# A change to a kernel

A Trainium2 kernel in raw Bass. Each change is traced through the code before it is run; then its result is given, and at the end why.

## The inputs

The reference program's inputs, by name, type and shape:

~~~text
x: float32 [100000, 64]
src: int32 [50000]
dst: int32 [50000]
edge_attr_64: float32 [50000, 64]
L0_gnn_W1: float32 [64, 64]
L0_gnn_b1: float32 [64]
L0_gnn_W2: float32 [64, 64]
L0_gnn_b2: float32 [64]
L1_gnn_deg_hist: int32 [32]
L1_gnn_W_e: float32 [64, 64]
L1_gnn_b_e: float32 [64]
L1_gnn_W_pre: float32 [192, 64]
L1_gnn_b_pre: float32 [64]
L1_gnn_W_post: float32 [832, 64]
L1_gnn_b_post: float32 [64]
L1_gnn_W_lin: float32 [64, 64]
L1_gnn_b_lin: float32 [64]
~~~

## The kernel

This version passes the check below. Parts that the changes do not touch are left out, as marked.

~~~python
import concourse.bass as bass
from concourse import mybir
from contextlib import ExitStack
F32, F16, BF16 = mybir.dt.float32, mybir.dt.float16, mybir.dt.bfloat16
I32, U32 = mybir.dt.int32, mybir.dt.uint32
ALU = mybir.AluOpType
ACT = mybir.ActivationFunctionType
AX = mybir.AxisListType.X
N, E, D, P = 100000, 50000, 64, 128
TILES = 4
GROUP = TILES * P
GROUPS = -(-E // GROUP)
# ... lines 13 to 19 left out
EP = GROUPS * GROUP
TAIL = (E - (GROUPS - 1) * GROUP) // TILES
DTAIL = (N - (2 * GROUPS - 1) * GROUP) // TILES
DEFAULT = EP
FAR = 1 << 20
# ... lines 25 to 29 left out
EPS = 1e-5
SYNC_WEIGHTS = 14
BINS = 32
assert GROUPS % SLOTS == 2 and 0 < DTAIL <= P and (E - (GROUPS - 1) * GROUP) % TILES == 0
def need(eng, sem, value):
    if not isinstance(value, int) or value > 0:
# ... lines 36 to 42 left out
        self.base, self.k = turn * self.n + self.start, 0
    def link(self, ins):
        ins.then_inc(self.sem, 1)
        self.k += 1
        self.eng.wait_ge(self.sem, self.base + self.k)
# ... lines 48 to 59 left out
def before(i, s, n=1):
    back = -((s - n) // SLOTS)
    if isinstance(i, int) and i < back:
        return None
    return (i - back if back else i), (s - n) % SLOTS
def following(i, s):
    if isinstance(i, int) and (i, s) == LAST:
# ... lines 67 to 71 left out
def late(i, s):
    return isinstance(i, int) and SLOTS * i + s >= GROUPS - SLOTS
def uses(s):
    return len(range(s, GROUPS, SLOTS))
def gnn(nc, x, src, dst, edge_attr, W1, b1, W2, b2, deg_hist, W_e, b_e, W_pre, b_pre,
        W_post, b_post, W_lin, b_lin, out):
    with ExitStack() as ctx:
        def sb(name, shape, dt=F32):
            return ctx.enter_context(nc.sbuf_tensor(name, shape, dt))
        def sem(name):
            return ctx.enter_context(nc.semaphore(name))
        def each_slot(name):
            return [sem(f"{name}_{s}") for s in range(SLOTS)]
        hop1 = nc.dram_tensor("hop1", (EP + 1, D), F32).ap()
        hop2 = nc.dram_tensor("hop2", (EP + 1, D), F32).ap()
        xboth_d = nc.dram_tensor("xboth_d", (GROUPS * P, 2 * TILES * D), F32).ap()
        slots_d = nc.dram_tensor("slots_d", (EP, 1), I32).ap()
        masks_d = nc.dram_tensor("masks_d", (1, 2 * EP), BF16).ap()
        sidx_d = nc.dram_tensor("sidx_d", (EP, 1), I32).ap()
        rec_d = nc.dram_tensor("rec_d", (EP, 5), I32).ap()
        low512_d = nc.dram_tensor("low512_d", (1, EP), F16).ap()
        frec_d = nc.dram_tensor("frec_d", (EP, 3), F32).ap()
# ... lines 94 to 100 stand in the diff
        part_i = sb("part_i", [R, GROUP], I32)
        rec_all = sb("rec_all", [R, GROUP, 5], I32)
        low512_all = sb("low512_all", [R, GROUP], F16)
        frec_all = sb("frec_all", [R, GROUP, 3])
        ends = sb("ends", [1, 2, P])
        first_idx = sb("first_idx", [P, 2, SLOTS, TILES], I32)
        carry = sb("carry", [1, R + 1])
        carry_col = sb("carry_col", [R, 1])
        upper = sb("upper", [P, P])
        iota_hi = sb("iota_hi", [P, COLS], F16)
        row_of = sb("row_of", [P, CHUNKS])
        hot_lo = [sb(f"hot_lo{k}", [P, P], F16) for k in range(TILES)]
# ... lines 113 to 118 left out
        eps_col = sb("eps_col", [P, 1])
        one_col = sb("one_col", [P, 1])
        sign = sb("sign", [P, 1])
        w1 = sb("w1", [D + 1, D])
        w2 = sb("w2", [D + 1, D])
        b1row = sb("b1row", [1, D])
        b1relu = sb("b1relu", [1, D])
        b2all = sb("b2all", [P, D])
        we = sb("we", [D, D])
        wcat = sb("wcat", [P, 2, D])
        wpd = sb("wpd", [D, D])
        wpdT = sb("wpdT", [D, D])
        weT = sb("weT", [D, P])
        be_col = sb("be_col", [D, 1])
        wpe2 = sb("wpe2", [D, 2, D])
        bpre2 = sb("bpre2", [P, 1])
        bias2 = sb("bias2", [P, 1])
        sbias2 = sb("sbias2", [P, 1])
        wlin = sb("wlin", [D, D])
        wpx = sb("wpx", [D, D])
        wpxT = sb("wpxT", [D, D])
        wps = sb("wps", [P, 6, D])
        wpsT = sb("wpsT", [D, 6, P])
        wsh = sb("wsh", [D, 3, 3, D])
        wsum = sb("wsum", [D, 3, D])
        wshT = sb("wshT", [D, 3, D])
        wshTx = sb("wshTx", [D, D])
        bpost_col = sb("bpost_col", [D, 1])
        blin_row = sb("blin_row", [1, D])
        brow = sb("brow", [1, 3, D])
        crow = sb("crow", [1, D])
        bias_top = sb("bias_top", [P, 1])
        wext = sb("wext", [P, 2, D])
        browc = sb("browc", [1, 3 * D])
        f_ms = sb("f_ms", [P, 3 * D])
        f_xn = sb("f_xn", [P, 3 * D])
        f_h = sb("f_h", [D + 1, 3 * D])
        w_dense = sb("w_dense", [D + 1, D])
        hist_i = sb("hist_i", [P, BINS], I32)
        hist = sb("hist", [P, BINS])
        bins = sb("bins", [P, BINS])
        logb = sb("logb", [P, BINS])
        hl = sb("hl", [P, BINS])
        avg = sb("avg", [P, 8])
        coef = sb("coef", [P, 3])
        two_col = sb("two_col", [P, 2])
        ps = ctx.enter_context(nc.psum_tensor("ps", [P, 8, 512], F32))
        s_init = sem("constants_set")
# ... lines 167 to 169 left out
        s_ld = sem("edges_loaded")
        s_wld = sem("weights_loaded")
        s_iota = sem("positions_set")
        s_dv = sem("setup_vector")
        s_pe = sem("setup_products")
        s_ac = sem("setup_scalar")
# ... lines 176 to 178 left out
        s_def = sem("defaults_stored")
        s_wrow = sem("weight_rows_moved")
# ... lines 181 to 183 left out
        L = []
        for layer in (1, 2):
            n = lambda t: f"{t}{layer}"
            b = {}
            b["rec"] = [sb(n(f"rec{s}_"), [P, TILES, 5], I32) for s in range(SLOTS)]
            b["xd"] = [sb(n(f"xd{s}_"), [P, HALF, D]) for s in range(SLOTS)]
            if layer == 2:
                b["slots"] = [sb(n(f"slots{s}_"), [P, TILES], I32) for s in range(SLOTS)]
                b["low512"] = [sb(n(f"low512{s}_"), [P, GROUP], F16) for s in range(SLOTS)]
            b["keep"] = [sb(n(f"kp{s}_"), [D, GROUP], BF16) for s in range(SLOTS)]
# ... lines 194 to 200 left out
            b["S"] = [sb(n(f"S{s}_"), [D + 1, GROUP]) for s in range(2)]
# ... lines 202 to 208 left out
            for t in ("rows_read", "squared", "std_ready", "h_ready", "transposed",
                      "dT_ready", "scanned", "hop_product", "dense_product", "hop_ready", "dense_ready",
                      "hot_ready", "counted" if layer == 1 else "looked_up"):
# ... lines 212 to 218 left out
        c["slots"] = [sb(f"slots3{s}", [P, TILES], I32) for s in range(SLOTS)]
        c["sidx"] = [sb(f"sidx3{s}", [P, TILES], I32) for s in range(SLOTS)]
# ... lines 221 to 231 left out
        c["r2"], c["r1"] = big[0:4], big[4:6]
        c["catT"], c["msT"] = big[10:12]
# ... lines 234 to 240 left out
        slot_i, slot_hi, slot_lo = rank.bitcast(I32), filled.bitcast(I32), incl.bitcast(I32)
# ... lines 242 to 251 left out
        def grp(ap, i, s, rows=P):
            if isinstance(i, int):
                r0 = (SLOTS * i + s) * GROUP
                return ap[r0:r0 + rows * TILES].rearrange("(p k) f -> p (k f)", k=TILES)
            return ap[bass.ds(i * (SLOTS * GROUP) + s * GROUP, rows * TILES)].rearrange("(p k) f -> p (k f)", k=TILES)
        def last(i, s):
            return isinstance(i, int) and (i, s) == LAST
        def dense_rows(ap, layer, i, s):
            full = not (layer == 2 and last(i, s))
            rows = P if full else DTAIL
            off = (layer - 1) * GROUPS * GROUP
            if isinstance(i, int):
                r0 = off + (SLOTS * i + s) * GROUP
                v = ap[r0:r0 + rows * TILES]
            else:
                v = ap[bass.ds(i * (SLOTS * GROUP) + s * GROUP + off, rows * TILES)]
            return v.rearrange("(p k) f -> p (k f)", k=TILES), rows
        def spread_row(ap, i, s, parts, n=GROUP, step=GROUP):
            if isinstance(i, int):
                at = (SLOTS * i + s) * step
                v = ap[:, at:at + n]
            else:
                v = ap[:, bass.ds(i * (SLOTS * step) + s * step, n)]
            return v.to_broadcast([parts, n])
        def both(i, s, lo, hi):
            if isinstance(i, int):
                v = xboth_d[(SLOTS * i + s) * P:(SLOTS * i + s + 1) * P]
            else:
                v = xboth_d[bass.ds(i * (SLOTS * P) + s * P, P)]
            return v[:, lo * D:hi * D]
        col = lambda v: v.rearrange("(p o) -> p o", o=1)
        row = lambda v: v.rearrange("(o f) -> o f", o=1)
# ... lines 284 to 298 stand in the diff
                  (we[:, :], W_e), (be_col[:, :], col(b_e)),
                  (wcat[0:D, :, :], twice(W_pre[D:2 * D, :])), (wpd[:, :], W_pre[0:D, :]),
                  (wpe2[:, :, :], twice(W_pre[2 * D:3 * D, :])), (bpre2[0:D, :], col(b_pre)), (bpre2[D:P, :], col(b_pre)),
                  (wlin[:, :], W_lin), (wpx[:, :], W_post[0:D, :]), (bpost_col[:, :], col(b_post)),
                  (blin_row[:, :], row(b_lin)), (hist_i[:, :], row(deg_hist).to_broadcast([P, BINS]))]
        MEAN, MIN, MAX, STD = range(4)
        post = W_post[D:13 * D, :].rearrange("(j a f) c -> a f j c", j=3, a=4)
        for q, (a0, a1) in enumerate(((MEAN, STD), (MAX, MIN))):
            wloads += [(wps[0:D, 3 * q:3 * q + 3, :], post[a0]), (wps[D:P, 3 * q:3 * q + 3, :], post[a1])]
        for a in (MEAN, MIN, MAX):
            wloads.append((wsh[:, :, a, :], post[a]))
        @block.sync
        def _(sp):
            def hold(sem, value):
                need(sp, sem, value)
                settle(sp)
            with nc.allow_non_contiguous_dma(reason="four edges on each partition, columns of a bias"):
# ... lines 316 to 322 stand in the diff
                    sp.dma_start(d, v).then_inc(s_wld, 16)
            sp.wait_ge(s_recready, 1)
            flat2 = lambda v: v.rearrange("(r c) f -> r (c f)", c=GROUP)
            for d, v in ((masks_d.rearrange("o (r c) -> (o r) c", c=2 * GROUP),
                          masks_b[:, :, :].rearrange("r m c -> r (m c)")),
                         (flat2(sidx_d), sidx_all[:, :]),
                         (flat2(rec_d), rec_all[:, :, :].rearrange("r c f -> r (c f)")),
                         (low512_d.rearrange("o (r c) -> (o r) c", c=GROUP), low512_all[:, :])):
                sp.dma_start(d, v).then_inc(s_rec, 16)
            sp.wait_ge(s_rec, 64)
            b, q = L
            flat3 = lambda t: t.rearrange("p k f -> p (k f)")
            def record(b, i, s):
# ... lines 336 to 341 left out
                sp.dma_start(flat3(b["rec"][s][:, :, :]), grp(rec_d, i, s)).then_inc(b["idx_loaded"][s], 16)
            def inputs(b, i, s):
                layer = 1 if b is L[0] else 2
                hold(b["dense_ready"], (SLOTS * i + s) - SLOTS + 1)
                hold(b["scanned"], (SLOTS * i + s) - SLOTS + 1)
                v, r = dense_rows(x, layer, i, s)
                sp.dma_start(flat3(b["x8"][s][0:r, TILES:2 * TILES, :]), v).then_inc(b["inputs_loaded"][s], 16)
                sp.dma_start(b["keep"][s][:, :], spread_row(masks_d, i, s, D, GROUP, 2 * GROUP)).then_inc(
                    b["inputs_loaded"][s], 16)
            def save_rows(b, i, s):
                hold(b["rows_gathered"][s], TILES * 16 * (i + 1))
                hold(b["ends_gathered"][s], HALF * 16 * (i + 1))
                if b is L[0]:
                    sp.dma_start(both(i, s, 0, TILES), flat3(b["x8"][s][:, 0:TILES, :])).then_inc(
                        b["rows_saved"][s], 16)
                    sp.dma_start(both(i, s, TILES, TILES + HALF), flat3(b["xd"][s][:, :, :])).then_inc(
                        b["rows_saved"][s], 16)
                else:
                    sp.dma_start(grp(slots_d, i, s), b["slots"][s][:, :]).then_inc(b["rows_saved"][s], 16)
                    sp.dma_start(both(i, s, TILES + HALF, 2 * TILES), flat3(b["xd"][s][:, :, :])).then_inc(
                        b["rows_saved"][s], 16)
            def save_results(b, i, s):
# ... lines 364 to 367 left out
                sp.dma_start(v, flat3(b["o"][s][0:r, :, :])).then_inc(b["dense_stored"][s], 16)
                sp.dma_start(grp(hop1 if b is L[0] else hop2, i, s), flat3(b["z"][s][:, :, :])).then_inc(
# ... lines 370 to 378 left out
            def look(i, s):
                hold(q["hot_ready"], (SLOTS * i + s) - SLOTS + 1)
                sp.dma_start(q["low512"][s][:, :], spread_row(low512_d, i, s, P)).then_inc(q["idx_loaded"][s], 16)
                record(q, i, s)
            turns(sp, step1, 9, SAVE)
# ... lines 384 to 394 left out
            def step2(i, s):
                if not (isinstance(i, int) and i == 0):
# ... lines 397 to 399 left out
            turns(sp, step2, 9)
            after_last(lambda i, s: inputs(q, i, s), GATHER)
            sp.wait_ge(s_fready, 6)
            sp.dma_start(frec_d.rearrange("(r c) f -> r (c f)", c=GROUP),
                         frec_all[:, :, :].rearrange("r c f -> r (c f)")).then_inc(s_rec, 16)
            def slots3(i, s):
                hold(c["hop2_gathered"][s], 64 * i)
                sp.dma_start(c["slots"][s][:, :], grp(slots_d, i, s)).then_inc(c["idx_loaded"][s], 16)
            def early3(i, s):
                hold(c["summed"], (SLOTS * i + s) - SLOTS + 1)
                sp.dma_start(flat3(c["x8"][s][:, :, :]), both(i, s, 0, 2 * TILES)).then_inc(c["inputs_loaded"][s], 16)
                hold(c["scanned"], 2 * (SLOTS * i + s - SLOTS + 1))
                sp.dma_start(c["masks"][s][:, :, :].rearrange("p m c -> p (m c)"),
                             spread_row(masks_d, i, s, P, 2 * GROUP, 2 * GROUP)).then_inc(c["inputs_loaded"][s], 16)
            for s in range(SLOTS):
                sp.wait_ge(q["rows_saved"][s], 32)
# ... lines 416 to 420 left out
            for s in range(SLOTS):
                sp.wait_ge(b["rows_saved"][s], 32 * uses(s))
                sp.wait_ge(q["rows_saved"][s], 32 * uses(s))
            for s in range(SLOTS):
                early3(0, s)
            for s in range(SLOTS):
                sp.wait_ge(q["hop_stored"][s], 16 * uses(s))
            sp.wait_ge(s_rec, 80)
            def degrees(i, s):
                hold(c["out_ready"], (SLOTS * i + s) - SLOTS + 1)
                sp.dma_start(c["frec"][s][:, :, :].rearrange("p k f -> p (k f)"),
                             grp(frec_d, i, s)).then_inc(c["degrees_loaded"][s], 16)
            def targets(i, s):
                hold(c["out_stored"][s], 64 * i)
                sp.dma_start(c["sidx"][s][:, :], grp(sidx_d, i, s)).then_inc(c["target_loaded"][s], 16)
            def step3(i, s):
                if not (isinstance(i, int) and i == 0):
# ... lines 438 to 440 left out
                sp.dma_start(flat3(c["y8"][s][:, TILES:2 * TILES, :]), grp(hop2, i, s)).then_inc(c["inputs_loaded"][s], 16)
                hold(c["catT_done"], (SLOTS * i + s) - 1)
                rows = TAIL if last(i, s) else P
                sp.dma_start(c["cat"][s % 2][0:rows, :, D:2 * D],
                             grp(edge_attr, i, s, rows).rearrange("p (k f) -> p k f", f=D)).then_inc(
                                 c["inputs_loaded"][s], 16)
                if before(i, s, SCAN):
                    degrees(*before(i, s, SCAN))
                if before(i, s, FINISH):
                    targets(*before(i, s, FINISH))
            turns(sp, step3, 9)
            after_last(degrees, SCAN)
            after_last(targets, FINISH)
            for s in range(SLOTS):
                sp.wait_ge(c["out_stored"][s], 64 * uses(s))
        @block.gpsimd
# ... lines 457 to 463 stand in the diff
                               pattern=[[1, P]], channel_multiplier=-1).then_inc(s_ident, 1)
            pool.iota(iota_hi[:, :], pattern=[[1, COLS]], base=0, channel_multiplier=0,
                      allow_small_or_imprecise_dtypes=True).then_inc(s_iota, 1)
            pool.iota(row_of[:, :], pattern=[[P, CHUNKS]], base=0, channel_multiplier=1,
                      allow_small_or_imprecise_dtypes=True).then_inc(s_iota, 1)
            pool.iota(bins[:, :], pattern=[[1, BINS]], base=1, channel_multiplier=0,
                      allow_small_or_imprecise_dtypes=True).then_inc(s_iota, 1)
            def gather(dest, table, index, done):
                pool.indirect_dma_start(dest, None, table, bass.IndirectOffsetOnAxis(ap=index.bitcast(U32), axis=0)
                                        ).then_inc(done, 16)
            def scatter(table, index, source, done):
                pool.indirect_dma_start(table, bass.IndirectOffsetOnAxis(ap=index.bitcast(U32), axis=0), source,
                                        None, bounds_check=N - 1, oob_is_err=False).then_inc(done, 16)
            b, q = L
            def ends(b, i, s, at):
                for k in range(HALF):
                    index = first_idx[:, 1, s, at + k:at + k + 1] if isinstance(i, int) and i == 0 else (
                        b["rec"][s][:, at + k, 1:2])
                    gather(b["xd"][s][:, k, :], x, index, b["ends_gathered"][s])
            def step1(i, s):
                if isinstance(i, int) and i == 0:
# ... lines 485 to 490 left out
                for k in range(TILES):
                    index = first_idx[:, 0, s, k:k + 1] if isinstance(i, int) and i == 0 else b["rec"][s][:, k, 0:1]
                    gather(b["x8"][s][:, k, :], x, index, b["rows_gathered"][s])
                if not late(i, s):
                    ends(b, i, s, 0)
            turns(pool, step1, last=SLOTS)
            after_last(lambda i, s: ends(b, i, s, 0), SLOTS)
            for s in range(SLOTS):
                ends(q, 0, s, HALF)
            for s in range(SLOTS):
                pool.wait_ge(b["hop_stored"][s], 16 * uses(s))
            pool.wait_ge(s_def, 32)
            def rows2(i, s):
# ... lines 504 to 507 left out
                if not late(i, s) and not (isinstance(i, int) and i == 0):
                    ends(q, i, s, HALF)
                pool.wait_ge(q["slots_found"], SLOTS * i + s + 1)
                settle(pool)
                for k in range(TILES):
                    gather(q["x8"][s][:, k, :], hop1, q["slots"][s][:, k:k + 1], q["rows_gathered"][s])
            turns(pool, rows2, last=SLOTS)
            after_last(lambda i, s: ends(q, i, s, HALF), SLOTS)
# ... lines 516 to 527 left out
            def step3(i, s):
# ... lines 529 to 531 left out
                for k in range(TILES):
                    gather(c["y8"][s][:, k, :], hop2, c["slots"][s][:, k:k + 1], c["hop2_gathered"][s])
# ... lines 534 to 538 left out
        def _(pe):
            pe.wait_ge(s_ident, 2)
            pe.wait_ge(s_iota, 1)
            pe.wait_ge(s_wld, 16 * len(wloads))
# ... lines 543 to 551 left out
            ins.then_inc(s_pe, 1)
            pe.wait_ge(s_dv, 1)
            for j in range(3):
                mm(ps[0:D, 3, j * D:(j + 1) * D], wsum[:, j, :], wpdT[:, :])
            mm(ps[:, 4, 0:1], wpe2[:, :, :].rearrange("p a f -> p (a f)"), be_col[:, :])
            mm(ps[:, 4, 64:128], weT[:, :], wpe2[:, 0, :])
            for j in range(3):
                mm(ps[:, 5, j * D:(j + 1) * D], wpsT[:, j, :], wlin[:, :])
            for j in range(3):
                mm(ps[:, 6, j * D:(j + 1) * D], wpsT[:, 3 + j, :], wlin[:, :])
            mm(ps[0:1, 7, 0:D], bpost_col[:, :], wlin[:, :]).then_inc(s_pe, 1)
            pe.wait_ge(s_dv, 2)
            mm(ps[0:D, 0, 0:D], wshTx[:, :], wlin[:, :])
            for j in range(1, 3):
                mm(ps[0:D, 0, j * D:(j + 1) * D], wshT[:, j, :], wlin[:, :])
            mm(ps[0:D, 1, 0:D], wpxT[:, :], wlin[:, :])
            for j in range(3):
                mm(ps[0:1, 2, 0:D], coef[:, j:j + 1], f_ms[:, j * D:(j + 1) * D], start=j == 0, stop=j == 2)
            mm(ps[0:1, 6, 0:3 * D], bias_top[:, :], f_ms[:, :], stop=False)
            mm(ps[0:1, 6, 0:3 * D], sbias2[:, :], f_xn[:, :], start=False).then_inc(s_pe, 1)
            pe.wait_ge(s_dv, 3)
            T(ps[0:1, 3, 0:R], cnt[:, GROUP - 1:GROUP], ident[0:R, 0:R])
            T(ps[0:1, 4, 0:R], whole[:, GROUP - 1:GROUP], ident[0:R, 0:R]).then_inc(s_pe, 1)
            pe.wait_ge(s_dv, 4)
            T(ps[0:R, 5, 0:1], carry[0:1, 0:R], ident[0:1, 0:1]).then_inc(s_pe, 1)
            pe.wait_ge(s_dv, 5)
            pe.wait_ge(s_wrow, 32)
            def dense_product(b, i, s):
                g = SLOTS * i + s
                pe.wait_ge(b["dT_ready"], g + 1)
                need(pe, b["dense_ready"], g)
                for k in range(TILES):
                    ins = mm(b["pO"][:, k * D:(k + 1) * D], b["dT"][s % 2][:, k * P:(k + 1) * P], w_dense[:, :])
                ins.then_inc(b["dense_product"], 1)
            def transposes(b, i, s):
                g = SLOTS * i + s
                pe.wait_ge(b["h_ready"], g + 1)
                if b is L[1]:
                    pe.wait_ge(b["rows_gathered"][s], TILES * 16 * (i + 1))
                need(pe, b["dT_ready"], g)
                need(pe, b["scanned"], g - 1)
                settle(pe)
# ... lines 594 to 607 left out
            def count(i, s, tiles):
                g = SLOTS * i + s
                for k in tiles:
                    pe.wait_ge(L[0]["hot_ready"], TILES * g + k + 1)
                    for h in range(2):
                        ins = mm(pCount[:, h, :], hot_lo[k][:, :], hot_hi[k][:, h * BANK:(h + 1) * BANK],
                                 start=isinstance(i, int) and g + k == 0, stop=last(i, s) and k == TILES - 1)
# ... lines 615 to 639 left out
            for h in range(2):
                mm(ps[:, 6 + h, 0:BANK], upper[:, :], counts[:, h * BANK:(h + 1) * BANK])
                ins = mm(ps[:, 4 + h, 0:BANK], ones[:, 0:P], counts[:, h * BANK:(h + 1) * BANK])
# ... lines 643 to 670 left out
            def finals(i, s):
# ... lines 672 to 675 left out
                for k in range(TILES):
                    mm(pF[:, k, 0:3 * D], c["r2"][s][:, k:GROUP:TILES], f_xn[:, :], stop=False)
                    mm(pF[:, k, 0:D], ident[:, :], c["x2"][s][:, TILES + k, :], start=False, stop=False)
                    mm(pF[:, k, 0:3 * D], c["hdT"][s][:, k * P:(k + 1) * P], f_h[:, :], start=False, stop=False)
                    ins = mm(pF[:, k, 0:3 * D], c["msT"][:, k * P:(k + 1) * P], f_ms[:, :], start=False)
# ... lines 681 to 688 left out
            def step3(i, s):
# ... lines 690 to 707 left out
                pe.wait_ge(c["catT_ready"], g + 1)
                need(pe, c["scanned"], 2 * g)
                mm(pC[:, :], wcat[:, :, :].rearrange("p a f -> p (a f)"), c["catT"][:, :]).then_inc(c["msg_done"], 1)
                mm(pX[:, :], wext[:, :, :].rearrange("p a f -> p (a f)"), c["catT"][:, :]).then_inc(c["ext_done"], 1)
            turns(pe, step3, 9)
            finals(*divmod(GROUPS - 3, SLOTS))
            spread_transposes(*divmod(GROUPS - 2, SLOTS))
            back(*LAST)
            finals(*divmod(GROUPS - 2, SLOTS))
            spread_transposes(*LAST)
            finals(*LAST)
        @block.scalar
# ... lines 720 to 739 stand in the diff
                for k in range(lo, 2 * TILES):
                    ins = A(b["sq"][:, k, :], b["xc"][:, k, :], ACT.Square, accum_out=b["st"][:, 1, k:k + 1])
                ins.then_inc(b["squared"], 1)
                act.wait_ge(b["squared"], g + 1)
                A(b["st"][:, 2, lo:], b["st"][:, 1, lo:], ACT.Sqrt, bias=eps_col[:, :],
                  scale=1.0 / D).then_inc(b["std_ready"], 1)
                between()
            def roots(b, lo, g, between=None):
                act.wait_ge(b["rows_read"], g + 1)
                A(b["sq"][:, lo:, :], b["xc"][:, lo:, :], ACT.Square).then_inc(b["squared"], 1)
                if between:
                    between()
                act.wait_ge(b["sumsq_ready"], g + 1)
                A(b["st"][:, 2, lo:], b["st"][:, 1, lo:], ACT.Sqrt, bias=eps_col[:, :],
                  scale=1.0 / D).then_inc(b["std_ready"], 1)
            for layer in (1, 2):
                b = L[layer - 1]
                def stores(i, s):
                    g = SLOTS * i + s
                    act.wait_ge(b["hop_product"], g + 1)
                    need(act, b["hop_stored"][s], 16 * i)
                    A(flat3(b["z"][s][:, :, :]), b["pZ"][:, 0:TILES * D],
                      ACT.Relu if layer == 1 else ACT.Copy).then_inc(b["hop_ready"], 1)
# ... lines 763 to 768 stand in the diff
                    if layer == 2 and isinstance(i, int) and SLOTS * i + s == 2:
                        act.wait_ge(s_fready, 1)
                        A(logd[:, :], deg[:, :], ACT.Ln, bias=one_col[0:R, :]).then_inc(s_ac, 1)
                def evacuate(i, s):
                    g = SLOTS * i + s
                    act.wait_ge(b["transposed"], g + 1)
                    need(act, b["dense_product"], g - 1)
                    A(b["dT"][s % 2][0:D, :], b["pD"][0:D, :], ACT.Copy).then_inc(b["dT_ready"], 1)
                turns(act, step, 9)
                evacuate(*LAST)
                after_last(stores, RESULT + 1)
            def scaled(i, s):
# ... lines 781 to 816 left out
                    scaled(*before(i, s, SCAN))
                act.wait_ge(c["hdT_done"], g + 1)
                need(act, c["final_done"], g - SLOTS + 1)
                A(c["hdT"][s][0:D, :], pH[0:D, :], ACT.Copy).then_inc(c["hdT_ready"], 1)
            def rest(i, s):
                spread_root(i, s)
                spread_out(i, s)
            turns(act, step3, 9)
            sums_in(*LAST)
            rest(*divmod(GROUPS - 2, SLOTS))
            scaled(*LAST)
            rest(*LAST)
# ... lines 829 to 841 stand in the diff
            V.memset(coef[:, :], 0.0)
            V.memset(brow[:, :, :], 0.0)
            V.memset(bias_top[:, :], 0.0)
            for b in L:
                for s in range(2):
                    V.memset(b["dT"][s % 2][D:D + 1, :], 1.0)
                    V.memset(b["S"][s % 2][D:D + 1, :], 1.0)
            chain = Order(dve, s_wready, 0)
# ... lines 850 to 856 stand in the diff
            V.tensor_scalar(masks_b[:, 1, :], keep[:, :], -1.0, -LOW, ALU.add, ALU.mult)
            V.tensor_copy(rec_all[:, :, 0], srci[:, :])
            V.tensor_scalar(rec_all[:, :, 1], dsti[:, :], float(N - 1), None, ALU.min)
            V.scalar_tensor_tensor(sidx_all[:, :], same_next[:, :], float(FAR), dsti[:, :], ALU.mult, ALU.add)
            rec_f = rec_all[:, :, :].bitcast(F32)
            link(V.tensor_scalar(part_i[:, :], dsti[:, :], P - 1, None, ALU.bitwise_and))
            link(V.tensor_copy(rec_f[:, :, 2], part_i[:, :]))
            link(V.tensor_scalar(part_i[:, :], dsti[:, :], P.bit_length() - 1, None, ALU.logical_shift_right))
            link(V.tensor_copy(rec_f[:, :, 3], part_i[:, :]))
            link(V.tensor_scalar(part_i[:, :], srci[:, :], P * CHUNKS - 1, None, ALU.bitwise_and))
            link(V.tensor_copy(low512_all[:, :], part_i[:, :]))
# ... lines 868 to 923 stand in the diff
                    V.scalar_tensor_tensor(deg[:, :], whole[:, :], carry_col[:, :], cnt[:, :], ALU.mult,
                                           ALU.add).then_inc(s_fready, 1)
                elif n <= 4:
                    dve.wait_ge(s_fready, 1)
                    V.reciprocal(frec_all[:, part, 0], deg[:, part])
                elif n <= 8:
                    dve.wait_ge(s_ac, 4)
                    V.reciprocal(rlogd[:, part], logd[:, part]).then_inc(s_fready, 1)
                elif n == 9:
                    dve.wait_ge(s_fready, 5)
                    V.tensor_scalar(frec_all[:, :, 1], logd[:, :], avg[0:R, 4:5], None, ALU.mult)
                    V.tensor_scalar(frec_all[:, :, 2], rlogd[:, :], avg[0:R, 3:4], None, ALU.mult).then_inc(s_fready, 1)
            def wide(t, n):
                return t.rearrange("p (k o) -> p k o", o=1).to_broadcast([P, n, D])
            def moments(o, b, rows, lo, n, g, first=None, second=None):
                hi = lo + n
                o.link(V.tensor_reduce(b["st"][:, 0, lo:hi], rows, AX, ALU.add))
                need(dve, b["squared" if b is not c else "sumsq_ready"], g)
                V.scalar_tensor_tensor(b["xc"][:, lo:hi, :], wide(b["st"][:, 0, lo:hi], n), -1.0 / D, rows,
                                       ALU.mult, ALU.add).then_inc(b["rows_read"], 1)
                if first:
                    first()
                if b is c:
                    dve.wait_ge(b["squared"], g + 1)
                    V.tensor_reduce(b["st"][:, 1, lo:hi], b["sq"][:, lo:hi, :], AX, ALU.add).then_inc(
# ... lines 949 to 952 left out
                o.link(V.reciprocal(b["st"][:, 3, lo:hi], b["st"][:, 2, lo:hi]))
            def scan12(b, i, s):
# ... lines 955 to 960 left out
                V.tensor_tensor_scan(b["S"][s % 2][0:D, :], b["keep"][s][:, :], b["pT"][s % 2][0:D, :], state,
                                     ALU.mult, ALU.add).then_inc(b["scanned"], 1)
            def dense12(b, i, s):
# ... lines 964 to 966 left out
                V.tensor_tensor(b["o"][s][:, :, :], b["pO"][:, 0:TILES * D].rearrange("p (k f) -> p k f", f=D),
                                b["x8"][s][:, TILES:2 * TILES, :], ALU.add).then_inc(b["dense_ready"], 1)
            def biased(b, i, s):
                dve.wait_ge(b["inputs_loaded"][s], 32 * i + 32)
                dx = b["x8"][s][:, TILES:2 * TILES, :]
                V.tensor_tensor(dx, dx, b2all[:, :].rearrange("p (o f) -> p o f", o=1).to_broadcast([P, TILES, D]),
                                ALU.add).then_inc(biased_rows, 1)
# ... lines 974 to 991 left out
            def find(i, s):
# ... lines 993 to 999 left out
                need(dve, q["slots_found"], g)
                for k in range(TILES):
                    pick = V.scalar_tensor_tensor(pFound[:, k, 0:WIDE], iota_hi[:, 0:WIDE],
                                                  q["rec"][s][:, k, 4:5].bitcast(F32), pFound[:, k, 0:WIDE],
                                                  ALU.is_equal, ALU.mult, accum_out=slot_f[:, k:k + 1])
                fo.link(pick)
                V.tensor_copy(q["slots"][s][:, :], slot_f[:, :]).then_inc(q["slots_found"], 1)
                fo.end()
            fo = Order(dve, find_order, 1)
            for layer in (1, 2):
                b = L[layer - 1]
                o = Order(dve, norm_order, 2, 2 * GROUPS * (layer - 1))
# ... lines 1012 to 1017 stand in the diff
                    dve.wait_ge(biased_rows, g + 1 + GROUPS * (layer - 1))
                    if layer == 1:
                        dve.wait_ge(b["rows_gathered"][s], TILES * 16 * (i + 1))
                    early, late = range(0, HALF), range(HALF, TILES)
                    def first():
                        if before(i, s, RESULT):
                            scan12(b, *before(i, s, RESULT))
                        if layer == 1:
                            one_hots(i, s, early)
                    def second():
                        if before(i, s, RESULT):
                            dense12(b, *before(i, s, RESULT))
                        if layer == 1:
# ... lines 1031 to 1035 left out
                    V.scalar_tensor_tensor(b["h8"][s % 2][:, lo:lo + n, :], b["xc"][:, lo:lo + n, :], 0.0,
                                           wide(b["st"][:, 3, lo:lo + n], n), ALU.max, ALU.mult).then_inc(
                                               b["h_ready"], 1)
                    o.end()
                def step2(i, s):
# ... lines 1041 to 1045 left out
                    if isinstance(i, int) and SLOTS * i + s >= GROW:
                        degrees(SLOTS * i + s - GROW)
                if layer == 1:
# ... lines 1049 to 1061 left out
                    for h in range(2):
                        state = incl[:, BANK - 1:BANK] if h else 0.0
                        cols = slice(h * BANK, (h + 1) * BANK)
                        to.link(V.tensor_tensor_scan(incl[:, cols], ones[:, cols], ps[:, 4 + h, 0:BANK], state,
                                                     ALU.mult, ALU.add))
                    to.link(V.tensor_tensor(halves(rank), halves(incl), ps[:, 4:6, 0:BANK], ALU.subtract))
                    to.link(V.scalar_tensor_tensor(halves(incl), halves(rank), -1.0 - DEFAULT, ps[:, 6:8, 0:BANK],
                                                   ALU.add, ALU.add))
                    to.link(V.tensor_tensor(counts, incl, filled, ALU.mult))
                    to.link(V.tensor_scalar(slot_i, counts, float(DEFAULT), None, ALU.add))
# ... lines 1072 to 1087 left out
            def spread(i, s):
# ... lines 1089 to 1094 left out
                V.tensor_scalar(c["var"][s % 2][:, :, :], c["m2"][:, :, :], 0.0, EPS, ALU.max, ALU.add).then_inc(
                    c["var_ready"], 1)
                oc.end()
            def scan_sums(i, s):
# ... lines 1099 to 1103 left out
                V.tensor_tensor_scan(c["r1"][s % 2][:, :], c["masks"][s][:, 0, :], pC[:, :],
                                     c["r1"][1 - s % 2][:, GROUP - 1:GROUP] if before(i, s) else 0.0,
                                     ALU.mult, ALU.add).then_inc(c["scanned"], 1)
            def scan_extremes(i, s):
# ... lines 1108 to 1110 left out
                V.tensor_tensor_scan(c["r2"][s][:, :], c["masks"][s][:, 1, :], pX[:, :],
                                     c["r2"][s - 1][:, GROUP - 1:GROUP] if before(i, s) else LOW,
                                     ALU.add, ALU.max).then_inc(c["scanned"], 1)
            def final(i, s):
# ... lines 1115 to 1119 left out
                od.link(V.tensor_tensor(c["t1"][:, :, :], pF[:, :, 2 * D:3 * D],
                                        c["frec"][s][:, :, 2:3].to_broadcast([P, TILES, D]), ALU.mult))
                for k in range(TILES):
                    ins = V.scalar_tensor_tensor(c["t2"][:, k, :], pF[:, k, D:2 * D], c["frec"][s][:, k, 1:2],
                                                 c["t1"][:, k, :], ALU.mult, ALU.add)
                od.link(ins)
                V.tensor_tensor(c["o"][s][:, :, :], pF[:, :, 0:D], c["t2"][:, :, :], ALU.add).then_inc(
                    c["out_ready"], 1)
                od.end()
            def step3(i, s):
# ... lines 1130 to 1134 left out
                V.tensor_tensor(c["x2"][s][:, :, :], c["x8"][s][:, :, :], c["y8"][s][:, :, :], ALU.add).then_inc(
# ... lines 1136 to 1145 left out
                V.scalar_tensor_tensor(c["cat"][s % 2][:, :, 0:D], c["xc"][:, 0:TILES, :], 0.0,
                                       wide(c["st"][:, 3, 0:TILES], TILES), ALU.max, ALU.mult)
                V.scalar_tensor_tensor(c["hd"][s % 2][:, :, :], c["xc"][:, TILES:, :], 0.0,
                                       wide(c["st"][:, 3, TILES:], TILES), ALU.max, ALU.mult).then_inc(c["h_ready"], 1)
# ... lines 1150 to 1159 left out
_INS = ['x', 'src', 'dst', 'edge_attr_64', 'L0_gnn_W1', 'L0_gnn_b1', 'L0_gnn_W2', 'L0_gnn_b2', 'L1_gnn_deg_hist',
# ... lines 1161 to 1177 left out
~~~

## The check

Each version is built for the chip and then run in the instruction-level simulator with its race detector on. The run must end, and the outputs must be finite and agree with the reference within bounds. A version can fail by a data race, a semaphore race, a deadlock, NaN or inf, wrong values, a read of memory that it has not written, or a refusal by the build. The simulator fills memory that was never written with NaN and refuses most reads of bytes that still belong to an earlier tile.

## Change 1, to the kernel above

~~~diff
--- before.py
+++ after.py
@@ -94,7 +94,9 @@
         R = GROUPS
         big = [sb(f"big{n}", [P, GROUP]) for n in range(12)]
         cnt, whole, deg, logd, rlogd, keep, same_next = (t[0:R, :] for t in big[0:7])
-        dsti, nexti, previ, srci = (t[0:R, :].bitcast(I32) for t in big[8:12])
+        halo = sb("halo", [R, GROUP + 2], I32)
+        previ, dsti, nexti = (halo[:, n:n + GROUP] for n in range(3))
+        srci = big[11][0:R, :].bitcast(I32)
         masks_b = sb("masks_b", [R, 2, GROUP], BF16)
         ones = sb("ones", [P, COLS])
         sidx_all = sb("sidx_all", [R, GROUP], I32)
@@ -284,15 +286,10 @@
         loads = []
         full = (R - 1) * GROUP
         flat = lambda v: v.rearrange("(r c) -> r c", c=GROUP)
-        loads += [(dsti[0:R - 1, :], flat(dst[0:full])),
-                  (dsti[R - 1:R, 0:E - full], row(dst[full:E])),
-                  (nexti[0:R - 1, :], flat(dst[1:full + 1])),
-                  (nexti[R - 1:R, 0:E - full - 1], row(dst[full + 1:E])),
-                  (previ[0:1, 1:GROUP], row(dst[0:GROUP - 1])),
-                  (previ[1:R - 1, :], flat(dst[GROUP - 1:full - 1])),
-                  (previ[R - 1:R, 0:E - full + 1], row(dst[full - 1:E])),
-                  (srci[0:R - 1, :], flat(src[0:full])),
-                  (srci[R - 1:R, 0:E - full], row(src[full:E]))]
+        overlapping = bass.AP(tensor=dst.tensor, offset=dst.offset + GROUP - 1, ap=[[GROUP, R - 2], [1, GROUP + 2]])
+        loads += [(halo[1:R - 1, :], overlapping), (halo[0:1, 1:GROUP + 2], row(dst[0:GROUP + 1])),
+                  (halo[R - 1:R, 0:E - full + 1], row(dst[full - 1:E]))]
+        src_loads = [(srci[0:R - 1, :], flat(src[0:full])), (srci[R - 1:R, 0:E - full], row(src[full:E]))]
         twice = lambda v: v.rearrange("f (o c) -> f o c", o=1).to_broadcast([D, 2, D])
         wloads = [(w1[0:D, :], W1), (w1[D:D + 1, :], row(b1)), (w2[0:D, :], W2), (w2[D:D + 1, :], row(b2)),
                   (b1row[:, :], row(b1)), (b2all[:, :], row(b2).to_broadcast([P, D])),
@@ -316,7 +313,7 @@
                 for n, v in enumerate((src, dst)):
                     sp.dma_start(first_idx[:, n, :, :], v[0:SLOTS * GROUP].rearrange(
                         "(g p k) -> p g k", p=P, k=TILES)).then_inc(s_first, 16)
-                sp.wait_ge(s_init, 4)
+                sp.wait_ge(s_init, 2)
                 for d, v in loads:
                     sp.dma_start(d, v).then_inc(s_ld, 16)
                 for d, v in wloads[:SYNC_WEIGHTS]:
@@ -457,7 +454,7 @@
         def _(pool):
             pool.memset(ident[:, :], 0.0).then_inc(s_ident0, 1)
             pool.wait_ge(s_ident0, 1)
-            pool.wait_ge(s_init, 5)
+            pool.wait_ge(s_init, 4)
             pool.affine_select(out=ident[:, :], in_=ident[:, :], compare_op=ALU.not_equal, fill=1.0, base=0,
                                pattern=[[-1, P]], channel_multiplier=1).then_inc(s_ident, 1)
             pool.affine_select(out=upper[:, :], in_=ones[:, 0:P], compare_op=ALU.is_ge, fill=0.0, base=0,
@@ -720,20 +717,23 @@
         def _(act):
             A = nc.scalar.activation
             with nc.allow_non_contiguous_dma(reason="columns of a bias"):
-                act.wait_ge(s_ld, 16 * len(loads))
+                act.wait_ge(s_init, 3)
+                for d, v in src_loads:
+                    act.dma_start(d, v).then_inc(s_ld, 16)
                 for d, v in wloads[SYNC_WEIGHTS:]:
                     act.dma_start(d, v).then_inc(s_wld, 16)
-            act.wait_ge(s_init, 4)
+            act.wait_ge(s_init, 5)
             act.wait_ge(s_iota, 3)
             A(logb[:, :], bins[:, :], ACT.Ln).then_inc(s_ac, 1)
             A(two_col[:, 0:1], one_col[:, :], ACT.Ln, bias=one_col[:, :]).then_inc(s_ac, 1)
             A(two_col[:, 1:2], one_col[:, :], ACT.Sqrt, bias=eps_col[:, :], scale=0.0).then_inc(s_ac, 1)
-            act.wait_ge(s_dv, 2)
-            act.dma_start(hop1[DEFAULT:DEFAULT + 1, :], b1relu[:, :]).then_inc(s_def, 16)
-            act.dma_start(hop2[DEFAULT:DEFAULT + 1, :], b2all[0:1, :]).then_inc(s_def, 16)
-            act.wait_ge(s_dv, 5)
-            act.dma_start(f_h[D:D + 1, :], browc[:, :]).then_inc(s_wrow, 16)
-            act.dma_start(w_dense[D:D + 1, :], crow[:, :]).then_inc(s_wrow, 16)
+            def weight_rows():
+                act.wait_ge(s_dv, 2)
+                act.dma_start(hop1[DEFAULT:DEFAULT + 1, :], b1relu[:, :]).then_inc(s_def, 16)
+                act.dma_start(hop2[DEFAULT:DEFAULT + 1, :], b2all[0:1, :]).then_inc(s_def, 16)
+                act.wait_ge(s_dv, 5)
+                act.dma_start(f_h[D:D + 1, :], browc[:, :]).then_inc(s_wrow, 16)
+                act.dma_start(w_dense[D:D + 1, :], crow[:, :]).then_inc(s_wrow, 16)
             flat3 = lambda t: t.rearrange("p k f -> p (k f)")
             def sums_of_squares(b, lo, g, between):
                 act.wait_ge(b["rows_read"], g + 1)
@@ -763,6 +763,8 @@
                 def step(i, s):
                     g = SLOTS * i + s
                     lo = 0 if layer == 1 else TILES
+                    if layer == 1 and isinstance(i, int) and g == 1:
+                        weight_rows()
                     sums_of_squares(b, lo, g, lambda: evacuate(*before(i, s)) if before(i, s) else None)
                     if before(i, s, RESULT + 1):
                         stores(*before(i, s, RESULT + 1))
@@ -829,13 +831,13 @@
         @block.vector
         def _(dve):
             V = nc.vector
-            V.memset(dsti[:, :], FAR).then_inc(s_init, 1)
-            V.memset(nexti[:, :], FAR).then_inc(s_init, 1)
-            V.memset(previ[:, :], -1).then_inc(s_init, 1)
-            V.memset(one_col[:, :], 1.0)
-            V.memset(eps_col[:, :], EPS)
+            V.memset(halo[:, :], FAR).then_inc(s_init, 1)
+            dve.wait_ge(s_init, 1)
+            V.memset(halo[0:1, 0:1], -1).then_inc(s_init, 1)
             V.memset(srci[:, :], 0).then_inc(s_init, 1)
             V.memset(ones[:, :], 1.0).then_inc(s_init, 1)
+            V.memset(one_col[:, :], 1.0)
+            V.memset(eps_col[:, :], EPS).then_inc(s_init, 1)
             V.memset(sign[0:D, :], 1.0)
             V.memset(sign[D:P, :], -1.0)
             V.memset(weT[:, 0:D], 0.0)
@@ -850,7 +852,7 @@
             chain.begin(0)
             link = chain.link
             link(V.memset(carry[:, :], 0.0))
-            dve.wait_ge(s_ld, 16 * len(loads))
+            dve.wait_ge(s_ld, 16 * (len(loads) + len(src_loads)))
             link(V.tensor_tensor(keep[:, :], dsti[:, :], previ[:, :], ALU.is_equal))
             link(V.tensor_tensor(same_next[:, :], dsti[:, :], nexti[:, :], ALU.is_equal))
             V.tensor_copy(masks_b[:, 0, :], keep[:, :])
@@ -868,56 +870,57 @@
             link(V.tensor_scalar(part_i[:, :], srci[:, :], (P * CHUNKS).bit_length() - 1, None,
                                  ALU.logical_shift_right))
             V.tensor_copy(rec_f[:, :, 4], part_i[:, :]).then_inc(s_recready, 1)
-            dve.wait_ge(s_wld, 16 * len(wloads))
-            dve.wait_ge(s_pe, 1)
-            V.tensor_copy(weT[:, D:P], ps[0:D, 0, 0:D])
-            V.tensor_copy(wpdT[:, :], ps[0:D, 0, D:2 * D])
-            V.tensor_copy(wpxT[:, :], ps[0:D, 0, 2 * D:3 * D])
-            V.tensor_copy(wpsT[:, 0:3, :].rearrange("p a f -> p (a f)"), ps[0:D, 1, 0:3 * P])
-            V.tensor_copy(wpsT[:, 3:6, :].rearrange("p a f -> p (a f)"), ps[0:D, 2, 0:3 * P])
-            link(V.tensor_tensor(wsum[:, :, :], wsh[:, :, MEAN, :], wsh[:, :, MIN, :], ALU.add))
-            V.tensor_tensor(wsum[:, :, :], wsum[:, :, :], wsh[:, :, MAX, :], ALU.add).then_inc(s_dv, 1)
-            dve.wait_ge(s_ac, 3)
-            link(V.tensor_copy(hist[:, :], hist_i[:, :]))
-            link(V.tensor_tensor(hl[:, :], hist[:, :], logb[:, :], ALU.mult))
-            link(V.tensor_reduce(avg[:, 0:1], hl[:, :], AX, ALU.add))
-            link(V.tensor_reduce(avg[:, 1:2], hist[:, :], AX, ALU.add))
-            link(V.reciprocal(avg[:, 2:3], avg[:, 1:2]))
-            link(V.tensor_tensor(avg[:, 3:4], avg[:, 0:1], avg[:, 2:3], ALU.mult))
-            link(V.reciprocal(avg[:, 4:5], avg[:, 3:4]))
-            link(V.reciprocal(avg[:, 5:6], two_col[:, 0:1]))
-            link(V.tensor_copy(coef[D:P, 0:1], two_col[D:P, 1:2]))
-            link(V.tensor_tensor(avg[:, 6:7], two_col[:, 0:1], avg[:, 4:5], ALU.mult))
-            link(V.tensor_tensor(avg[:, 7:8], avg[:, 3:4], avg[:, 5:6], ALU.mult))
-            link(V.tensor_tensor(coef[D:P, 1:2], avg[D:P, 6:7], two_col[D:P, 1:2], ALU.mult))
-            link(V.tensor_tensor(coef[D:P, 2:3], avg[D:P, 7:8], two_col[D:P, 1:2], ALU.mult))
-            dve.wait_ge(s_pe, 2)
-            V.tensor_copy(wshT[:, :, :].rearrange("p a f -> p (a f)"), ps[0:D, 3, 0:3 * D])
-            V.tensor_tensor(wshTx[:, :], ps[0:D, 3, 0:D], wpxT[:, :], ALU.add)
-            link(V.tensor_tensor(bias2[:, :], ps[:, 4, 0:1], bpre2[:, :], ALU.add))
-            V.tensor_tensor(sbias2[:, :], bias2[:, :], sign[:, :], ALU.mult)
-            for a in range(2):
-                V.tensor_copy(wcat[D:P, a, :], ps[D:P, 4, D:2 * D])
-            V.tensor_copy(bias_top[0:D, :], bias2[0:D, :])
-            link(V.tensor_copy(f_ms[:, :], ps[:, 5, 0:3 * D]))
-            V.tensor_copy(wext[:, 0, :], wcat[:, 0, :])
-            V.tensor_scalar(wext[:, 1, :], wcat[:, 1, :], -1.0, None, ALU.mult)
-            V.tensor_scalar(f_xn[:, :], ps[:, 6, 0:3 * D], sign[:, :], None, ALU.mult)
-            V.tensor_scalar(b1relu[:, :], b1row[:, :], 0.0, None, ALU.max)
-            V.tensor_tensor(brow[:, 0, :], ps[0:1, 7, 0:D], blin_row[:, :], ALU.add).then_inc(s_dv, 1)
-            V.tensor_tensor_scan(cnt[:, :], keep[:, :], ones[0:R, 0:GROUP], 0.0, ALU.mult, ALU.add)
-            V.tensor_tensor_scan(whole[:, :], keep[:, :], keep[:, :], 1.0, ALU.mult, ALU.mult).then_inc(s_dv, 1)
-            dve.wait_ge(s_pe, 4)
-            V.tensor_copy(ends[:, 0, 0:R], ps[0:1, 3, 0:R])
-            link(V.tensor_copy(ends[:, 1, 0:R], ps[0:1, 4, 0:R]))
-            V.tensor_tensor_scan(carry[:, 1:R + 1], ends[:, 1, 0:R], ends[:, 0, 0:R], 0.0, ALU.mult,
-                                 ALU.add).then_inc(s_dv, 1)
-            V.tensor_copy(f_h[0:D, :], ps[0:D, 0, 0:3 * D])
-            V.tensor_copy(w_dense[0:D, :], ps[0:D, 1, 0:D])
-            V.tensor_tensor(browc[:, :], ps[0:1, 6, 0:3 * D], brow[:, :, :].rearrange("o a f -> o (a f)"), ALU.add)
-            V.tensor_tensor(crow[:, :], ps[0:1, 2, 0:D], brow[:, 0, :], ALU.add).then_inc(s_dv, 1)
-            dve.wait_ge(s_pe, 5)
-            link(V.tensor_copy(carry_col[:, :], ps[0:R, 5, 0:1]))
+            def weights():
+                dve.wait_ge(s_wld, 16 * len(wloads))
+                dve.wait_ge(s_pe, 1)
+                V.tensor_copy(weT[:, D:P], ps[0:D, 0, 0:D])
+                V.tensor_copy(wpdT[:, :], ps[0:D, 0, D:2 * D])
+                V.tensor_copy(wpxT[:, :], ps[0:D, 0, 2 * D:3 * D])
+                V.tensor_copy(wpsT[:, 0:3, :].rearrange("p a f -> p (a f)"), ps[0:D, 1, 0:3 * P])
+                V.tensor_copy(wpsT[:, 3:6, :].rearrange("p a f -> p (a f)"), ps[0:D, 2, 0:3 * P])
+                link(V.tensor_tensor(wsum[:, :, :], wsh[:, :, MEAN, :], wsh[:, :, MIN, :], ALU.add))
+                V.tensor_tensor(wsum[:, :, :], wsum[:, :, :], wsh[:, :, MAX, :], ALU.add).then_inc(s_dv, 1)
+                dve.wait_ge(s_ac, 3)
+                link(V.tensor_copy(hist[:, :], hist_i[:, :]))
+                link(V.tensor_tensor(hl[:, :], hist[:, :], logb[:, :], ALU.mult))
+                link(V.tensor_reduce(avg[:, 0:1], hl[:, :], AX, ALU.add))
+                link(V.tensor_reduce(avg[:, 1:2], hist[:, :], AX, ALU.add))
+                link(V.reciprocal(avg[:, 2:3], avg[:, 1:2]))
+                link(V.tensor_tensor(avg[:, 3:4], avg[:, 0:1], avg[:, 2:3], ALU.mult))
+                link(V.reciprocal(avg[:, 4:5], avg[:, 3:4]))
+                link(V.reciprocal(avg[:, 5:6], two_col[:, 0:1]))
+                link(V.tensor_copy(coef[D:P, 0:1], two_col[D:P, 1:2]))
+                link(V.tensor_tensor(avg[:, 6:7], two_col[:, 0:1], avg[:, 4:5], ALU.mult))
+                link(V.tensor_tensor(avg[:, 7:8], avg[:, 3:4], avg[:, 5:6], ALU.mult))
+                link(V.tensor_tensor(coef[D:P, 1:2], avg[D:P, 6:7], two_col[D:P, 1:2], ALU.mult))
+                link(V.tensor_tensor(coef[D:P, 2:3], avg[D:P, 7:8], two_col[D:P, 1:2], ALU.mult))
+                dve.wait_ge(s_pe, 2)
+                V.tensor_copy(wshT[:, :, :].rearrange("p a f -> p (a f)"), ps[0:D, 3, 0:3 * D])
+                V.tensor_tensor(wshTx[:, :], ps[0:D, 3, 0:D], wpxT[:, :], ALU.add)
+                link(V.tensor_tensor(bias2[:, :], ps[:, 4, 0:1], bpre2[:, :], ALU.add))
+                V.tensor_tensor(sbias2[:, :], bias2[:, :], sign[:, :], ALU.mult)
+                for a in range(2):
+                    V.tensor_copy(wcat[D:P, a, :], ps[D:P, 4, D:2 * D])
+                V.tensor_copy(bias_top[0:D, :], bias2[0:D, :])
+                link(V.tensor_copy(f_ms[:, :], ps[:, 5, 0:3 * D]))
+                V.tensor_copy(wext[:, 0, :], wcat[:, 0, :])
+                V.tensor_scalar(wext[:, 1, :], wcat[:, 1, :], -1.0, None, ALU.mult)
+                V.tensor_scalar(f_xn[:, :], ps[:, 6, 0:3 * D], sign[:, :], None, ALU.mult)
+                V.tensor_scalar(b1relu[:, :], b1row[:, :], 0.0, None, ALU.max)
+                V.tensor_tensor(brow[:, 0, :], ps[0:1, 7, 0:D], blin_row[:, :], ALU.add).then_inc(s_dv, 1)
+                V.tensor_tensor_scan(cnt[:, :], keep[:, :], ones[0:R, 0:GROUP], 0.0, ALU.mult, ALU.add)
+                V.tensor_tensor_scan(whole[:, :], keep[:, :], keep[:, :], 1.0, ALU.mult, ALU.mult).then_inc(s_dv, 1)
+                dve.wait_ge(s_pe, 4)
+                V.tensor_copy(ends[:, 0, 0:R], ps[0:1, 3, 0:R])
+                link(V.tensor_copy(ends[:, 1, 0:R], ps[0:1, 4, 0:R]))
+                V.tensor_tensor_scan(carry[:, 1:R + 1], ends[:, 1, 0:R], ends[:, 0, 0:R], 0.0, ALU.mult,
+                                     ALU.add).then_inc(s_dv, 1)
+                V.tensor_copy(f_h[0:D, :], ps[0:D, 0, 0:3 * D])
+                V.tensor_copy(w_dense[0:D, :], ps[0:D, 1, 0:D])
+                V.tensor_tensor(browc[:, :], ps[0:1, 6, 0:3 * D], brow[:, :, :].rearrange("o a f -> o (a f)"), ALU.add)
+                V.tensor_tensor(crow[:, :], ps[0:1, 2, 0:D], brow[:, 0, :], ALU.add).then_inc(s_dv, 1)
+                dve.wait_ge(s_pe, 5)
+                link(V.tensor_copy(carry_col[:, :], ps[0:R, 5, 0:1]))
             def degrees(n):
                 part = slice(GROUP // 4 * ((n - 1) % 4), GROUP // 4 * ((n - 1) % 4 + 1))
                 if n == 0:
@@ -1012,6 +1015,8 @@
                 lo, n = (0, 2 * TILES) if layer == 1 else (TILES, TILES)
                 def grow(i, s):
                     g = SLOTS * i + s
+                    if layer == 1 and isinstance(i, int) and g == 1:
+                        weights()
                     o.begin(g)
                     if not before(i, s):
                         biased(b, i, s)
~~~

### Trace

1. The diff, in order.
- `halo` [R, 514] I32 replaces three views of `big[8:11]`; `previ`, `dsti`, `nexti` are shifted slices. `srci` stays on `big[11]`.
- `loads` shrinks to three DMAs; `src_loads` holds two.
- SP waits for `s_init` 2 instead of 4, and Pool for 4 instead of 5.
- ACT waits for `s_init` 3, issues `src_loads` on `s_ld`, then the late weights, then waits for `s_init` 5. `weight_rows()` moves into layer 1, g == 1.
- The DVE memsets are reordered, and the `s_ld` wait covers both lists.
- The weight setup, with its waits on `s_wld`, `s_pe` and `s_ac`, becomes `weights()`, called in `grow` at layer 1, g == 1.

2. Shapes of the halo loads. GROUP = 512, GROUPS = R = 98, `full` = 97*512 = 49664. `overlapping` starts at 511, has 96 rows of step 512 and 514 elements: row r covers 512r-1 to 512r+512. Row 96 ends at 49664, below 50000. Row 0 takes `dst[0:513]` into columns 1 to 513. Row 97 takes 337 elements from 49663. Column 0 is the previous target, column 1 the present one, column 2 the next. All three slices are right and in bounds.

3. Padding values. In row 97, `dsti` is real at positions 0 to 335. At position 336 `previ` is real and `dsti` is FAR, so keep = 0. From 337 on, both are FAR, so keep becomes 1 where the old -1 gave 0. Does this reach an output? `same_next` is 1 there, including position 511, whose next value is column 513 = FAR. So `sidx` = 2*FAR, and the scatter has `bounds_check=N - 1, oob_is_err=False`. Padding follows all real edges in the scans and begins with a zero keep, so no real row takes anything from it. Counts reach at most 176, which is finite. This suspicion closes.

4. Init counts. `V.memset(halo...)` gives 1; `dve.wait_ge(s_init, 1)` orders the overlapping write of `halo[0:1, 0:1]`, which gives 2; srci 3; ones 4; eps 5, with one_col before it. SP's value 2 covers all halo writes. ACT's value 3 covers `srci`. Pool's value 4 covers `ones`, and ACT's 5 covers the two columns on the in-order DVE. One engine makes all five increments, so no other increment can meet a wait.

5. `s_ld` total. Three SP DMAs and two ACT DMAs give 80, and the DVE waits for 16*(3+2) = 80, the full sum. Two queues share the semaphore, but only the full total is awaited in the printed lines. The removed ACT wait on `s_ld` guarded no weight destination: the printed early memsets do not write the tiles from `wloads[14:]`.

6. Can the moved blocks deadlock? The DVE runs g = 0 through `grow`. ACT at g = 0 has `before` None, so `evacuate` is not called, and it finishes `squared` and `std_ready`. PE stands at setup waiting for `s_dv` 1. The DVE at g = 1 enters `weights()`; `s_pe` 1 depends on `s_wld`, `s_ident` and `s_iota`. `s_ac` 3 came before ACT's turns. PE then takes `s_dv` 1 and 2, `s_dv` 3 gives `s_pe` 4, `s_dv` 4 gives `s_pe` 5, and `s_dv` 5 releases ACT's last two DMAs and `s_wrow` 32. ACT at g = 1 waits at its start for `s_dv` 2 and 5, while the DVE needs nothing new from ACT inside `weights()`. No cycle appears. `dense_product` comes after PE's `s_wrow` wait, and Pool's `s_def` 32 stands before layer 2. PSUM banks read in `weights()` are still used by PE only for setup, as PE is held by the same chain.

7. What else did the moved waits cover? The old `dve.wait_ge(s_wld, 16 * len(wloads))` stood before every layer step. Now group 0 runs before it. In `grow` at i = 0, s = 0: the condition `g == 1` is false, then `o.begin(0)`, then `if not before(i, s): biased(b, i, s)`. In `before(0, 0)`, back = -((0-1)//SLOTS) = 1, and 0 < 1 returns None, so `biased` runs.

8. `biased(b, 0, 0)` waits only with `dve.wait_ge(b["inputs_loaded"][s], 32 * i + 32)`, that is 32, and then reads `b2all[:, :]` as the second operand. Who writes `b2all`? `wloads` entry 5, `(b2all[:, :], row(b2).to_broadcast([P, D]))`, is within the first 14, so SP issues it with `.then_inc(s_wld, 16)`. Does some wait order that DMA before this read?

9. Waits held by the DVE up to that read: `s_ld` 80 covers the dst and src loads; `inputs_loaded[0]` 32 covers x rows and keep. SP, before issuing those inputs, takes `s_recready` 1 and `s_rec` 64; neither counts a weight DMA. No printed SP wait names `s_wld`. PE waits for `s_wld`, but nothing from PE reaches the DVE before group 0: `s_pe` is first waited inside `weights()`. ACT does not wait for `s_wld` in the printed lines either.

10. Could SP's queue order close it? The weight DMA is issued before the input DMAs on the same queue. The Trainium skill's page "DMA: Bandwidth & Descriptors" says two DMAs through one engine are not ordered in their writes, completion is not FIFO per issuing engine, and the awaited completion semaphore is the ordering a kernel has. The later `inputs_loaded` count is therefore not proof that `b2all` has landed. The write of `b2all` and the DVE read of it are unordered. By timing the weights would probably have landed, so the value may be right, but the ordering is absent.

11. A second exposed use: `one_hots` runs for group 0 within `first()`. Its lines are left out, so its own waits cannot be judged. The old waits on `s_pe` 1 and `s_ac` 3, which carried `s_iota`, no longer precede it. `rows_gathered` is issued by Pool after the iotas, but no printed wait on the DVE names `s_iota`. It adds some risk and no certain finding.

12. SBUF growth is 514*4 = 2056 bytes per partition for `halo`; the total cannot be formed. `memset`, `is_equal` and DMA on int32 SBUF slices are operands of kinds used already.

13. Weighing: halo geometry, semaphore totals and the chain of setup products hold. The unordered pair on `b2all` exists on every schedule, at the first group, and is the first fault expected. A NaN from an early read would need the DMA to be very late. The forecast is a data race report, with the remaining doubt being whether the detector takes one issuing queue as ordered.

Verdict before the run: it fails with a data race (chance of passing: 17 in 100).

### Result

The version failed with a data race.

~~~text
RaceCondition: Single-core race (core 0)
READ(iota_hi) without proper synchronization with prior op WRITE(iota_hi) which is Pool instruction #9, but this READ is only synchronized with Pool instructions through #5.
Prior Instruction I-1691 :  PL Iota out=[dt.float16@iota_hi_set:[[784, 128], [1, 784]]] pattern=[[1, 784]] base=0 channel_multiplier=0  update:S[positions_set]++1
Current Instruction I-6061 : DVE TensorScalarPtr wait:S[idx_loaded_l1_0]>=16 out=[dt.float16@hot_lo0_set:[[128, 128], [1, 128]]] in=[dt.float16@iota_hi_set:[[784, 128], [1, 128]], dt.float32@rec0_1_set+2:[[20, 128], [1, 1]]] op0=AluOpType.is_equal reverse0=False op1=AluOpType.bypass reverse1=False apply_transpose=False is_tensor_scalar_addr=False is_scalar_tensor_tensor=False is_tensor_tensor_scan=False negate_second_output=False 
~~~

## Trying a fix

The message pairs the DVE read of `iota_hi` that builds `hot_lo0` (I-6061, waiting for `idx_loaded_l1_0` at 16) with Pool's iota, Pool instruction #9; the DVE is ordered only through Pool #5. Step 11 left this open. Formerly `s_pe` 1 and `s_ac` 3, both behind `s_iota`, preceded group 0. Moving them into `weights()`, called at `g == 1`, removed that order. Moving the `s_wld` wait likewise exposed `b2all`, as steps 8 to 10 say. A repair has to order the iotas and weight loads before group 0. Waits just before `def weights()` do so once, for every later vector read, and leave the product setup deferred; `s_wld` is only meaningful at its full total, since SP and ACT share it.

~~~diff
--- before.py
+++ after.py
@@ -871,6 +871,7 @@
                                  ALU.logical_shift_right))
             V.tensor_copy(rec_f[:, :, 4], part_i[:, :]).then_inc(s_recready, 1)
+            dve.wait_ge(s_iota, 3)
+            dve.wait_ge(s_wld, 16 * len(wloads))
             def weights():
-                dve.wait_ge(s_wld, 16 * len(wloads))
                 dve.wait_ge(s_pe, 1)
                 V.tensor_copy(weT[:, D:P], ps[0:D, 0, 0:D])
~~~

`s_iota` reaches 3 only after Pool's three iotas, and the full `s_wld` total covers `b2all`, so both reads become ordered. No cycle appears: Pool needs `s_init` 4, SP issues its weights before waiting for `s_recready`, and ACT needs `s_init` 3. No memory is added. The remaining risk is another dependency in the left-out lines that the moved `s_pe` or `s_ac` wait carried, which the first report may have hidden. A pass is more likely than not. Chance of passing: 80 in 100.

The patched version failed with a data race.

~~~text
PsumBankConflict: PSUM bank conflict (core 0): PE WRITE(ps) and the earlier DVE READ(ps) both use PSUM bank 5, partitions 0-31, and nothing orders them: the earlier instruction is DVE instruction #93 and engine PE is only synchronized with DVE instructions through #92. Two engines may not access one 2048-byte PSUM bank within the same 32-partition quadrant at the same time, reads included and whether or not their bytes overlap (here partitions 0-97 on DVE and 0-127 on PE): the bank is one single-ported RAM per partition and the hardware does not arbitrate. On trn2 the NEFF runs to completion and NRT reports TRAINIUM_NC_ERROR_TYPE_PSUM_COLLISION (NRT_EXEC_COMPLETED_WITH_ERR, code 1004), a colliding read can return corrupted data and a colliding Activation or DVE write is mostly dropped; measured for every pairing of a PE write, an Activation read or write and a DVE read or write in one block, clean across quadrants and across banks. Order the two with a semaphore wait, or put them on different banks. (neuron-cc's scheduler fences such pairs, in a pass concourse does not run; Tile seri
~~~

### A second try, on top of the first

The first fault is gone; another that it hid now shows. PE writes PSUM bank 5 while the DVE's read there, DVE instruction #93, is unordered: PE is ordered only through DVE #92. The DVE partitions 0-97 match `R` = 98 and `ps[0:R, 5, 0:1]`, copied to `carry_col` after the increment to `s_dv` 5 that releases PE. Before the change this copy preceded group 0's `h_ready`; now group 0 is normalised before `weights()`, so after `s_dv` 5 and `s_wrow` nothing holds PE for the copy. The PE write is likely in `count`. A repair can place the read before the increment. PE's transpose into bank 5 needs only `s_dv` 4, so the copy can stand ahead of it, and `s_dv` 5 then covers every setup read of PSUM.

~~~diff
--- before.py
+++ after.py
@@ -917,10 +917,10 @@
                 V.tensor_tensor_scan(carry[:, 1:R + 1], ends[:, 1, 0:R], ends[:, 0, 0:R], 0.0, ALU.mult,
                                      ALU.add).then_inc(s_dv, 1)
+                dve.wait_ge(s_pe, 5)
+                link(V.tensor_copy(carry_col[:, :], ps[0:R, 5, 0:1]))
                 V.tensor_copy(f_h[0:D, :], ps[0:D, 0, 0:3 * D])
                 V.tensor_copy(w_dense[0:D, :], ps[0:D, 1, 0:D])
                 V.tensor_tensor(browc[:, :], ps[0:1, 6, 0:3 * D], brow[:, :, :].rearrange("o a f -> o (a f)"), ALU.add)
                 V.tensor_tensor(crow[:, :], ps[0:1, 2, 0:D], brow[:, 0, :], ALU.add).then_inc(s_dv, 1)
-                dve.wait_ge(s_pe, 5)
-                link(V.tensor_copy(carry_col[:, :], ps[0:R, 5, 0:1]))
             def degrees(n):
                 part = slice(GROUP // 4 * ((n - 1) % 4), GROUP // 4 * ((n - 1) % 4 + 1))
~~~

The DVE now reads bank 5 before the instruction that raises `s_dv` to 5, and PE waits for that value before layer work, so the pair is ordered. PE reaches `s_pe` 5 after `s_dv` 4 alone, so no cycle arises, and no semaphore total changes. The `link` count stays the same. What remains is a third dependency in left-out lines that the postponed setup used to carry; that is less likely now, as all setup PSUM reads precede `s_dv` 5. Chance of passing: 82 in 100.

The patched version passed the check.

The passing run confirms that both reported faults are gone, and the patch cures them; it was not run on a chip. The try's placing of the PE write in `count` is a guess at left-out lines. Group 0 now gives up its overlap with the weight loads, and the copies to `f_h` and `w_dense` wait for `s_pe` 5. No run tested the `s_wld` hunk alone, so its need for `b2all` is not proven.

## Why change 1 failed

A read of what another engine wrote needs a chain of waits back to that write. This follows from the first message and the code. The printed `rows_gathered` wait did not supply the order.

The second rule is that two engines on one PSUM bank and quadrant need an order even when their bytes differ. An increment covers only the reads placed up to it, and the copy to `carry_col` stood behind the last one that PE had awaited when it wrote bank 5. Before the change, group 0's `hot_ready` came after that copy; it protected the copy if the PE write is in `count`, which waits for `hot_ready`.

The order on the bank is missing on a chip too. Stale data in `iota_hi` is unlikely, given the long work before the read. For the bank, the Trainium skill's page "PSUM — Partial Sum Buffer" says that the hardware does not arbitrate and raises an error if the accesses meet. Neither was run there.

The trace in hindsight. The trace reached its verdict mainly by another pair. Step 10 chose `b2all`; the first message reports `iota_hi`, which step 11 ranked as "some risk and no certain finding", though it did name the lost `s_pe` and `s_ac` waits. Its caution rested on the left-out `one_hots` lines.

Step 13's "the first fault expected" is false: `biased(b, 0, 0)` reads `b2all` earlier in the DVE's order, and the message names the other pair. Step 6's "PE is held by the same chain" is false: after `s_dv` 5 and `s_wrow` 32 PE was free, while the copy from `ps` bank 5 came later in `weights()`. The second run reported that bank. Step 13's claim that the chain of setup products holds fails for the same reason.

The patched version orders `b2all` by `s_wld` and bank 5 by `s_dv` 5, behind the moved copy. Neither message objects to `b2all`, although the DVE reads it before it builds `hot_lo0`. The Trainium skill's page "DMA: Bandwidth & Descriptors" says that each engine's increment lands only after that engine's earlier writes. The `b2all` and `x` loads both cover 128 partitions, so by that page's rule both should use all 16 engines, and the full `inputs_loaded` count may already cover `b2all`. Step 10's conclusion, and the first try's sentence that the moved `s_wld` wait exposed `b2all`, are therefore not borne out.

To carry over. When a setup block moves behind the first loop trip, list every wait in it, including those it carries from other engines (`s_ac` for `s_iota`). For each, find the first trip's reads, and the last PSUM read that a following wait no longer covers.
